# Mamba selective-scan layer followed by a mixture-of-experts layer with top-k routing

A Trainium2 kernel in raw Bass, and a series of changes to it. Each change is traced through the code, then its result is given.

The kernel walks `B * HB` half sequences, and each half has `G` = 64 groups of two states over eight channel blocks of 128. In every group Act makes `decay`, Vector builds the input and scans it, Pool multiplies by C, and PE sums the states into `pY`. Slot tables place the other work of a half (projection, convolution, step size, gate, transposes, norm and router) at fixed groups, and slots that are negative or above 63 run it in an earlier or later half. A later part finds the top-k threshold by bits and applies the expert matrix in high and low parts. Ordering between engines comes from counted semaphores, with `n(b, o, K, k)` giving the running count for half `o` of batch `b`.

## The inputs

The reference program's inputs, by name, type and shape:

~~~text
x: float32 [4, 1024, 1024]
ctx_1024: float32 [4, 1024, 512]
g_xattn: float32 [1]
g_ffn: float32 [1]
L0_xattn_in_proj_w: float32 [1024, 512]
L0_xattn_conv_w: float32 [1024, 1, 4]
L0_xattn_conv_b: float32 [1024]
L0_xattn_x_proj_w: float32 [64, 1024]
L0_xattn_dt_proj_w: float32 [1024, 32]
L0_xattn_dt_proj_b: float32 [1024]
L0_xattn_A_log: float32 [1024, 16]
L0_xattn_D: float32 [1024]
L0_ffn_router_w: float32 [1024, 16]
L0_ffn_router_b: float32 [16]
L0_ffn_expert_w: float32 [1024, 1024]
L0_ffn_expert_b: float32 [1024]
~~~

## The kernel

This version passes the check below. Parts that the changes do not touch are left out, as marked.

~~~python
from contextlib import ExitStack
import numpy as np
import concourse.bass as bass
from concourse import mybir
ALU = mybir.AluOpType
ACT = mybir.ActivationFunctionType
AX = mybir.AxisListType
F32 = mybir.dt.float32
U32 = mybir.dt.uint32
F32R = mybir.dt.float32r
P = 128
B, L, D = 4, 1024, 1024
DM = 512
KC = DM // P
E = D // P
NS = 16
R = 32
TAPS = 4
HB = 2
T = L // HB
TT = T // P
NC = B * HB
NX = 16
TOPK = B * L // NX
EPS = 1e-5
GN = 2
GQ = NS // GN
G = E * GQ
NST = 4
BITS = 30
HALO = TAPS - 1
LOW_BITS = 12
IN_SLOT = [s - G for s in (1, 4, 8, 12, 16, 20, 24, 27)]
XIN_SLOT = [s + 7 for s in IN_SLOT]
CONV_SLOT = [s + 8 for s in IN_SLOT]
SILU_SLOT, XP_SLOT, LOW_SLOT = [40 - G], [s - G for s in (41, 42, 43, 44)], [50 - G]
DTP_SLOT = [-14] + [GQ * e - 16 for e in range(1, E)]
SP_SLOT = [GQ * e - 9 for e in range(E)]
REST_SLOT = [s + 1 for s in SP_SLOT]
DT_SLOT = [s + 2 for s in SP_SLOT]
DIAG_SLOT = [GQ * e + 4 for e in range(E)]
SKIP_SLOT = [GQ * e + 7 for e in range(E)]
SZ_SLOT = [10, 42]
Y_SLOT = [s + 5 for s in SKIP_SLOT]
YT_SLOT = [17, 22] + [s + 1 for s in Y_SLOT[2:]]
RES_SLOT = [s + 7 for s in YT_SLOT]
LN2_SLOT = [84 + 14 * t for t in range(TT)]
RS_SLOT = [s + 1 for s in LN2_SLOT]
XF_SLOT = [s + 6 for s in LN2_SLOT]
XFP_SLOT = [s + 7 * f + 1 for s in XF_SLOT for f in range(2)]
XFT_SLOT = [s + 6 for s in XFP_SLOT]
LG_SLOT = [s + 1 for s in XFT_SLOT]
SMI_SLOT, EXP_SLOT, SMO_SLOT = [LG_SLOT[-1] + 4], [LG_SLOT[-1] + 9], [LG_SLOT[-1] + 10]
def at(slots, g, began):
    return [(i, s // G) for i, s in enumerate(slots) if s % G == g and s // G <= began]
def n(b, o, K, k):
    return b * (HB * K) + (o * K + k)
def wait(eng, sem, value):
    if not (isinstance(value, int) and value <= 0):
        eng.wait_ge(sem, value)
def mamba_moe(nc, x, ctxT, g_xattn, g_ffn, winT, conv_w, conv_b, xpT, dtpT, dt_b, a_log, dvec,
              router_w, router_b, expert_w, expert_b, consts, row_masks, out):
    with ExitStack() as ctx:
        def sb(name, shape, dt=F32):
            return ctx.enter_context(nc.sbuf_tensor(name, shape, dt))
        def bank(name):
            return ctx.enter_context(nc.psum_tensor(name, [P, 512], F32))
        def sem(name):
            return ctx.enter_context(nc.semaphore(name))
        bc_dram = nc.dram_tensor("bc_scratch", [NC + 1, 2 * NS, T], F32, kind="Internal").ap()
        x2_dram = nc.dram_tensor("x2_scratch", [NC, P, TT, D], F32, kind="Internal").ap()
        xfT_dram = nc.dram_tensor("xfT_scratch", [NC, TT, P, E * P], F32, kind="Internal").ap()
# ... lines 73 to 96 left out
        u = [sb(f"u{i}", [P, E, T]) for i in range(2)]
        sp3 = sb("sp3", [P, 3, T])
        dt = [sb(f"dt{i}", [P, T]) for i in range(2)]
        dtu = [sb(f"dtu{i}", [P, T]) for i in range(2)]
        y = sb("y", [P, T])
        xpr = sb("xpr", [2 * R, T])
        decay = [sb(f"decay{i}", [P, GN, T]) for i in range(2)]
        states = [sb(f"states{i}", [P, GN, T]) for i in range(2)]
        carry = sb("carry", [P, E, NS])
        xr = [sb(f"xr{i}", [P, D]) for i in range(2)]
        xfT = sb("xfT", [P, E // 2, P])
        stats = [sb(f"stats{i}", [P, TT, 2, 6]) for i in range(2)]
        mv1 = sb("mv1", [P, B, E, 2])
        ve1 = sb("ve1", [P, B, E])
# ... lines 111 to 125 left out
        with ExitStack() as scan:
            def scan_sb(name, shape):
                return scan.enter_context(nc.sbuf_tensor(name, shape, F32))
            bbc = scan_sb("bbc", [P, NS, T])
            cbc = scan_sb("cbc", [P, NS, T])
            decay += [scan_sb(f"decay{i}", [P, GN, T]) for i in range(2, NST)]
            states += [scan_sb(f"states{i}", [P, GN, T]) for i in range(2, NST)]
        whi = sb("whi", [P, E, D], F32R)
        wlo = sb("wlo", [P, E, D], F32R)
# ... lines 135 to 211 left out
        NW = 11
        EXP_LN = "natural_log_exp_and_others"
        def state_of(o, g):
            return states[g % NST]
        def tiles_of(t):
            return [t[:, 2 * i:2 * i + 2, :].rearrange("p s t -> p (s t)") for i in range(t.shape[1] // 2)]
# ... lines 218 to 220 left out
        def eT(e):
            return slice(e * P, (e + 1) * P)
# ... lines 223 to 241 left out
        def _(sp):
            def w(dst, src):
                sp.dma_start(dst, src).then_inc(s_w, 16)
            def load_ctx(b, o):
                wait(sp, s_in, n(b, o, E, 0))
                sp.dma_start(ctx_sb[:], ctxT[b * HB + o]).then_inc(s_ctx, 16)
            def load_win(b, o, j):
                wait(sp, s_in, n(b, o, E, j - 1))
                sp.dma_start(win[j % 2][:], winT[j]).then_inc(s_win[j % 2], 16)
            def store_x2(b, o):
                wait(sp, s_x2, n(b, o, E, E))
                sp.dma_start(x2_dram[b * HB + o], xt[:]).then_inc(s_x2w, 16)
            def load_dtp(b, o, e):
                wait(sp, s_dtm, n(b, o, E, e - 1))
                sp.dma_start(dtp[e % 2][:], dtpT[e]).then_inc(s_dtp[e % 2], 16)
            def load_gate(b, o, part):
                wait(sp, s_y, n(b, o, E, part * (E // 2)))
                h = o % HB
                src = x_rows[b + o // HB].rearrange("(e p) d -> p e d", p=P)[
                    :, part * (E // 2):(part + 1) * (E // 2), h * T:(h + 1) * T]
                sp.dma_start(sz[:], src).then_inc(s_zx, 16)
            def load_stage(j, part):
                for t in range(part * 2, part * 2 + 2):
                    k = j * TT + t
                    sp.dma_start(stage[k], x_rows[k // E, (k % E) * P:(k % E + 1) * P, :]).then_inc(s_stage[j], 16)
            def load_x(b, o):
                wait(sp, s_x2w, n(b, o, 16, 0))
                sp.dma_start(xt[:], x[b * HB + o].rearrange("(t p) d -> p t d", p=P)).then_inc(s_x, 16)
            def load_xr(b, o, t):
                wait(sp, s_xfp, n(b, o, 2 * TT, 2 * (t - 1)))
                sp.dma_start(xr[t % 2][:], x2_dram[b * HB + o, :, t, :]).then_inc(s_xr[t % 2], 16)
            def store_xfT(b, o, f):
                wait(sp, s_xfT, n(b, o, 2 * TT, f + 1))
                half_of = slice((f % 2) * 512, (f % 2 + 1) * 512)
                sp.dma_start(xfT_dram[b * HB + o, f // 2, :, half_of], xfT[:].rearrange("p k t -> p (k t)")).then_inc(s_xfw, 16)
            def store_bc(b, o):
                wait(sp, s_low, n(b, o, 1, 1))
                sp.dma_start(bc_dram[b * HB + o], xpr[R:2 * R, :]).then_inc(s_bcw, 16)
                wait(sp, s_bcw, n(b, o, 16, 16))
            def load_bc(b, o, q):
                wait(sp, s_hc, n(b, o - 1, G, (E - 1) * GQ + q + 1))
                for k, dst in ((0, bbc), (NS, cbc)):
                    src = bc_dram[b * HB + o, k + GN * q:k + GN * (q + 1), :].rearrange("s t -> (s t)")
                    src = src.rearrange("(a f) -> a f", a=1).broadcast_to([P, GN * T])
                    sp.dma_start(dst[:, GN * q:GN * (q + 1), :].rearrange("p s t -> p (s t)"), src) \
                        .then_inc(s_bcq[q], 16)
            WIN_SLOT = [IN_SLOT[j] - G + 1 for j in (E - 2, E - 1)] + [IN_SLOT[j] + 1 for j in range(E - 2)]
            GATE_SLOT = [s - 6 for s in SZ_SLOT]
            ST_SLOT = [9 + G]
            LX_SLOT = [9]
            XR_SLOT = [9 + G] * 2 + [XFP_SLOT[1] + 1, XFP_SLOT[3] + 1]
            XFW_SLOT = [s + 1 for s in XFT_SLOT]
            CTX_SLOT = [IN_SLOT[-1] - G + 1]
            BC_SLOT = [LOW_SLOT[0] + 1]
            DTW_SLOT = [DTP_SLOT[e] - 15 for e in range(E)]
            BCQ_SLOT = [q - GQ for q in range(GQ)]
# ... lines 298 to 318 left out
            def half(b, o, began):
                for g in range(G):
                    side(b, o, g, began)
# ... lines 322 to 351 left out
            def load_w(k):
                wait(sp, s_lo, k - 3)
                sp.dma_start(wraw[k % 4], expert_w[k * P:(k + 1) * P, :]).then_inc(s_wr[k % 4], 16)
# ... lines 355 to 361 left out
            load_xr(B, -1, 1)
            sp.wait_ge(s_dt, n(B, 0, E, 1))
            sp.wait_ge(s_sp, n(B, 0, E, 2))
            for q in range(GQ):
# ... lines 366 to 380 left out
            def load_tile(c, t, k):
                wait(sp, s_lo, k + (E - (TT - 1)) if not isinstance(c, int) or c else 0)
                sp.dma_start(lt[t], xfT_dram[c, t]).then_inc(s_lx[t], 16)
                wait(sp, s_o, k - (TT - 1))
                sp.dma_start(x2t[t], x2_dram[c, :, t, :]).then_inc(s_l2[t], 16)
            def store_tile(c, t, k):
                sp.wait_ge(s_o, k + 1)
                sp.dma_start(out[c, t * P:(t + 1) * P, :], ot[t]).then_inc(s_out[t], 16)
# ... lines 389 to 399 left out
        def _(pe):
            def inproj(b, o, j, part):
                ks = range(part * (KC // 2), (part + 1) * (KC // 2))
                if part == 0:
                    inproj_waits(b, o, j)
                for k in ks:
                    mm = pe.matmul(pA[j % 2][:], win[j % 2][:, k, :], ctx_sb[:, k, :], start=(k == 0), stop=(k == KC - 1))
                if part == 1:
                    mm.then_inc(s_in, 1)
            def inproj_waits(b, o, j):
                wait(pe, s_ctx, n(b, o, 16, 16))
                wait(pe, s_win[j % 2], n(b, o, 16 * E // 2, 16 * (j // 2 + 1)))
                wait(pe, s_xin, n(b, o, E, j - 1))
                if j == 0:
                    wait(pe, s_low, n(b, o, 1, 0))
            def xproj(b, o, part):
                if part == 0:
                    wait(pe, s_u, n(b, o, 1, 1))
                    wait(pe, s_xin, n(b, o, E, E))
                for e in range(part * 2, part * 2 + 2):
                    mm = pe.matmul(pA[0][0:2 * R, :], xp[:, e, :], u[o % 2][:, e, :], start=(e == 0), stop=(e == E - 1))
                if part == 3:
                    mm.then_inc(s_xp, 1)
            def dtproj(b, o, e):
                wait(pe, s_low, n(b, o, 1, 1))
                wait(pe, s_dtp[e % 2], n(b, o, 16 * E // 2, 16 * (e // 2 + 1)))
                wait(pe, s_sp, n(b, o, E, e))
                pe.matmul(pD[:], dtp[e % 2][:], xpr[0:R, :], start=True, stop=True).then_inc(s_dtm, 1)
            def sum_states(b, o, g):
                e = g // GQ
                wait(pe, s_hc, n(b, o, G, g + 1))
                if g % GQ == 0:
                    wait(pe, s_y, n(b, o, E, e - 1))
                for i in range(GN):
                    mm = pe.matmul(pY[e % 2][:], ident, state_of(o, g)[:, i, :],
                                   start=(g % GQ == 0 and i == 0), stop=False)
                    mm.then_inc(s_ns, 1)
            def add_skip(b, o, e):
                wait(pe, s_diag, n(b, o, E, e + 1))
                pe.matmul(pY[e % 2][:], ddiag[e % 2][:], u[o % 2][:, e, :], start=False, stop=True).then_inc(s_skip, 1)
            def turn_y(b, o, e):
                wait(pe, s_y, n(b, o, E, e + 1))
                wait(pe, s_x2, n(b, o, E, e))
                if e == 0:
                    wait(pe, s_x, n(b, o, 16, 16))
                pe.matmul(pT[:].rearrange("p (t d) -> p t d", t=TT), ident, xt[:, :, eT(e)], start=True, stop=False)
                for t in range(TT):
                    mm = pe.matmul(pT[:, eT(t)], y[:, eT(t)], tgid[:], start=False, stop=(t == TT - 1))
                mm.then_inc(s_yT, 1)
            def turn_xf(b, o, f):
                t = f // 2
                wait(pe, s_xf, n(b, o, TT, t + 1))
                wait(pe, s_xfT, n(b, o, 2 * TT, f))
                for k in range(4):
                    mm = pe.transpose(pF[:, eT(k)], xr[t % 2][:, eT(4 * (f % 2) + k)], ident)
                mm.then_inc(s_xfp, 1)
            def logits(b, o, f):
                t = f // 2
                wait(pe, s_xfT, n(b, o, 2 * TT, f + 1))
                if f == 0:
                    wait(pe, s_sm, n(b, o - 1, 6, 1))
                for k in range(4):
                    mm = pe.matmul(pL[:, t * NX:(t + 1) * NX], xfT[:, k, :], rw[:, 4 * (f % 2) + k, :],
                                   start=(f % 2 == 0 and k == 0), stop=(f % 2 == 1 and k == 3))
                mm.then_inc(s_lgm, 1)
            def side(b, o, g, began):
# ... lines 466 to 469 left out
                for j, k in at([s + 1 for s in IN_SLOT], g, began):
                    inproj(b, o - k, j, 1)
                for i, k in at(XP_SLOT, g, began):
                    xproj(b, o - k, i)
                for e, k in at(DTP_SLOT, g, began):
                    dtproj(b, o - k, e)
                late(b, o, g, began)
            def late(b, o, g, began, least=0):
                for e, k in at(YT_SLOT, g, began):
                    if k >= least:
                        turn_y(b, o - k, e)
                for f, k in at(XFP_SLOT, g, began):
                    if k >= least:
                        turn_xf(b, o - k, f)
                for t, k in at(LG_SLOT, g, began):
                    if k >= least:
                        logits(b, o - k, t)
            def half(b, o, began):
                for g in range(G):
                    sum_states(b, o, g)
                    side(b, o, g, began)
# ... lines 491 to 547 left out
        def _(act):
            def xin_ready(b, o, j):
                wait(act, s_in, n(b, o, E, j + 1))
                wait(act, s_cv, n(b, o, HALO * E, HALO * (j - 1)))
                if j == 0:
                    wait(act, s_skip, n(b, o - 2, E, E))
                first = o % HB == 0
                nc.scalar.copy(xin[j % 2][:, 0:HALO], zero3[:] if first else halo[:, j, :])
                nc.scalar.copy(xin[j % 2][:, HALO:], pA[j % 2][:])
                if first:
                    nc.scalar.copy(halo[:, j, :], pA[j % 2][:, T - HALO:T])
                nc.scalar.activation(u[o % 2][:, j, :], pA[j % 2][:], ACT.Identity, bias=cb[:, j:j + 1],
                                     scale=cw[:, j, HALO:HALO + 1]).then_inc(s_xin, 1)
            def silu_u(b, o):
                wait(act, s_cv, n(b, o, HALO * E, HALO * E))
                uu = u[o % 2][:].rearrange("p e t -> p (e t)")
                nc.scalar.activation(uu, uu, ACT.Silu).then_inc(s_u, 1)
                nc.scalar.preload_act_table_set(EXP_LN)
            def low(b, o):
                wait(act, s_xp, n(b, o, 1, 1))
                wait(act, s_dtm, n(b, o, E, 0))
                wait(act, s_bcw, n(b, o, 16, 0))
                nc.scalar.copy(xpr[:], pA[0][0:2 * R, :]).then_inc(s_low, 1)
            def softplus(b, o, e):
                k = n(b, o, 2 * E, 2 * e)
                wait(act, s_dtm, n(b, o, E, e + 1))
                wait(act, s_dt, n(b, o, E, e))
                bias = dtb[:, e:e + 1]
                nc.scalar.activation(sp3[:, 0, :], pD[:], ACT.Abs, bias=bias).then_inc(s_spa, 1)
                act.wait_ge(s_spa, k + 1)
                nc.scalar.activation(sp3[:, 0, :], sp3[:, 0, :], ACT.Exp, scale=-1.0).then_inc(s_spa, 1)
                act.wait_ge(s_spa, k + 2)
                nc.scalar.activation(sp3[:, 1, :], sp3[:, 0, :], ACT.Identity, bias=1.0)
                nc.scalar.activation(sp3[:, 2, :], sp3[:, 0, :], ACT.Ln, bias=1.0)
                nc.scalar.activation(dt[e % 2][:], pD[:], ACT.Relu, bias=bias).then_inc(s_sp, 1)
            def decays(b, o, g):
                e, q = divmod(g, GQ)
                if q == 0:
                    wait(act, s_dt, n(b, o, E, e + 1))
                wait(act, s_scan, n(b, o, G, g - (NST - 1)))
                for i in range(GN):
                    s = e * NS + q * GN + i
                    a = nc.scalar.activation(decay[g % NST][:, i, :], dt[e % 2][:], ACT.Exp, scale=an[:, s:s + 1])
                a.then_inc(s_dec, 1)
            def diagonal(b, o, e):
                wait(act, s_skip, n(b, o, E, e - 1))
                nc.scalar.activation(ddiag[e % 2][:], ident, ACT.Copy, scale=dv[:, e:e + 1]).then_inc(s_diag, 1)
            def residual(b, o, e):
                wait(act, s_yT, n(b, o, E, e + 1))
                nc.scalar.copy(xt[:, :, eT(e)], pT[:].rearrange("p (t d) -> p t d", t=TT)).then_inc(s_x2, 1)
            def norm_x2(b, o, t):
                wait(act, s_rs2, n(b, o, TT, t + 1))
                nc.scalar.activation(xr[t % 2][:], xr[t % 2][:], ACT.Identity, bias=nb2[:, t:t + 1],
                                     scale=rs2[:, t:t + 1]).then_inc(s_xf, 1)
            def xfT_out(b, o, f):
                t = f // 2
                wait(act, s_xfp, n(b, o, 2 * TT, f + 1))
                wait(act, s_lgm, n(b, o, 2 * TT, f))
                wait(act, s_xfw, n(b, o, 16 * 2 * TT, 16 * f))
                nc.scalar.copy(xfT[:].rearrange("p k t -> p (k t)"), pF[:]) \
                    .then_inc(s_xfT, 1)
            def gate_silu(b, o, part):
                if part == 0:
                    wait(act, s_cur, n(b, o, 1, 1))
                wait(act, s_zx, n(b, o, 32, 16 * (part + 1)))
                for i in range(E // 2):
                    e = part * (E // 2) + i
                    nc.scalar.activation(sz[:, i, :], sz[:, i, :], ACT.Silu, bias=cur[:, 1, e:e + 1],
                                         scale=cur[:, 0, e:e + 1]).then_inc(s_sz, 1)
                nc.scalar.preload_act_table_set(EXP_LN)
            def router_exp(b, o):
                wait(act, s_sm, n(b, o, 6, 3))
                nc.scalar.activation(lg[:], lg[:], ACT.Exp).then_inc(s_ex, 1)
            def late(b, o, g, began, least=0):
                for e, k in at(RES_SLOT, g, began):
                    if k >= least:
                        residual(b, o - k, e)
                for f, k in at(XFT_SLOT, g, began):
                    if k >= least:
                        xfT_out(b, o - k, f)
                for t, k in at(XF_SLOT, g, began):
                    if k >= least:
                        norm_x2(b, o - k, t)
                for _, k in at(EXP_SLOT, g, began):
                    if k >= least:
                        router_exp(b, o - k)
            def half(b, o, began):
                for g in range(G):
                    decays(b, o, g)
                    for e, k in at(DIAG_SLOT, g, began):
                        diagonal(b, o - k, e)
                    for j, k in at(XIN_SLOT, g, began):
                        xin_ready(b, o - k, j)
                    for _, k in at(SILU_SLOT, g, began):
                        silu_u(b, o - k)
                    for _, k in at(LOW_SLOT, g, began):
                        low(b, o - k)
                    for e, k in at(SP_SLOT, g, began):
                        softplus(b, o - k, e)
                    for part, k in at(SZ_SLOT, g, began):
                        gate_silu(b, o - k, part)
                    late(b, o, g, began)
            act.wait_ge(s_w, 16 * NW)
            nc.scalar.activation(al[:], al[:], ACT.Exp).then_inc(s_c, 1)
            nc.scalar.activation(tg[:], gg[:], ACT.Tanh).then_inc(s_c, 1)
            nc.scalar.preload_act_table_set(EXP_LN)
            act.wait_ge(s_c, 6)
            for j in range(E):
                xin_ready(0, 0, j)
# ... lines 657 to 660 left out
            for h in range(HB):
                half(0, h, h)
            with act.Fori(1, B) as b:
                for h in range(HB):
                    half(b, h, 2)
            def high_w(k):
                act.wait_ge(s_cut, k + 1)
                nc.scalar.copy(whi[:, k, :], cut[k % 2]).then_inc(s_hi, 1)
            def high_tile(t, k):
                act.wait_ge(s_cut, k + (E + 1))
                wait(act, s_mm, k - 1)
                nc.scalar.copy(thi[t % 2][:], cut[t % 2]).then_inc(s_hi, 1)
            for h in range(HB):
# ... lines 674 to 679 left out
            for t in range(TT):
                high_tile(t, t)
            with act.Fori(1, NC) as c:
                for t in range(TT):
                    high_tile(t, c * TT + t)
        @block.vector
        def _(dve):
            def conv(b, o, j, i):
                if i == 0:
                    wait(dve, s_xin, n(b, o, E, j + 1))
                else:
                    dve.wait_ge(s_cv, n(b, o, HALO * E, HALO * j + i))
                nc.vector.scalar_tensor_tensor(out=u[o % 2][:, j, :], in0=xin[j % 2][:, i:i + T],
                                               scalar=cw[:, j, i:i + 1], in1=u[o % 2][:, j, :],
                                               op0=ALU.mult, op1=ALU.add).then_inc(s_cv, 1)
            def log1p_rest(b, o, e):
                wait(dve, s_sp, n(b, o, E, e + 1))
                nc.vector.scalar_tensor_tensor(out=sp3[:, 1, :], in0=sp3[:, 1, :], scalar=-1.0, in1=sp3[:, 0, :],
                                               op0=ALU.add, op1=ALU.subtract).then_inc(s_e1, 1)
            def input_of(b, o, g, i):
                e, q = divmod(g, GQ)
                if i == 0:
                    if q == 0:
                        wait(dve, s_dt, n(b, o, E, e + 1))
                    if e == 0:
                        wait(dve, s_bcq[q], n(b, o, 32, 32))
                wait(dve, s_ns, n(b, o, GN * G, GN * (g - NST) + i + 1))
                nc.vector.tensor_tensor(state_of(o, g)[:, i, :], dtu[e % 2][:], bbc[:, GN * q + i, :], ALU.mult) \
                    .then_inc(s_dbu, 1)
            def keep_carry(b, o, g):
                e, q = divmod(g, GQ)
                dve.wait_ge(s_scan, n(b, o, G, g + 1))
                nc.vector.tensor_copy(carry[:, e, q * GN:(q + 1) * GN], state_of(o, g)[:, :, T - 1]).then_inc(s_carry, 1)
            def group(b, o, g):
                e, q = divmod(g, GQ)
                input_of(b, o, g, 0)
                if g and o % HB == 0:
                    keep_carry(b, o, g - 1)
                elif g == 0 and o % HB == 1:
                    keep_carry(b, o - 1, G - 1)
                for i in range(1, GN):
                    input_of(b, o, g, i)
                st = state_of(o, g)
                for i in range(GN):
                    dve.wait_ge(s_dbu, n(b, o, GN * G, GN * g + i + 1))
                    if i == 0:
                        wait(dve, s_dec, n(b, o, G, g + 1))
                    s = q * GN + i
                    sc = nc.vector.tensor_tensor_scan(st[:, i, :], decay[g % NST][:, i, :], st[:, i, :],
                                                      0.0 if o % HB == 0 else carry[:, e, s:s + 1],
                                                      ALU.mult, ALU.add)
                sc.then_inc(s_scan, 1)
            def y_out(b, o, e):
                wait(dve, s_skip, n(b, o, E, e + 1))
                wait(dve, s_sz, n(b, o, E, e + 1))
                wait(dve, s_yT, n(b, o, E, e))
                nc.vector.tensor_tensor(y[:], pY[e % 2][:], sz[:, e % (E // 2), :], ALU.mult).then_inc(s_y, 1)
            def ln1_stats(j):
                if j >= 2:
                    dve.wait_ge(s_ln1, 2 * (j - 1))
                dve.wait_ge(s_stage[j], 16 * TT)
                for t in range(TT):
                    for i in range(2):
                        z = nc.vector.bn_stats(stats[j % 2][:, t, i, :], stage[j * TT + t][:, i * 512:(i + 1) * 512])
                z.then_inc(s_ln1, 1)
                dve.wait_ge(s_ln1, 2 * j + 1)
                for t in range(TT):
                    k = j * TT + t
                    z = nc.vector.bn_aggr(mv1[:, k // E, k % E, :], stats[j % 2][:, t, :, :].rearrange("p a s -> p (a s)"))
                z.then_inc(s_ln1, 1)
            def ln1_bias():
                dve.wait_ge(s_rs1, 1)
                nc.vector.scalar_tensor_tensor(out=ln1[:, :, 1, :], in0=mv1[:, :, :, 0], scalar=-1.0, in1=ln1[:, :, 0, :],
                                               op0=ALU.mult, op1=ALU.mult).then_inc(s_ln1b, 1)
                dve.wait_ge(s_ln1b, 2)
            def row_ln1(b, o):
                wait(dve, s_sz, n(b, o, E, 0))
                nc.vector.tensor_scalar(cur[:], ln1[:, b, :, :], 1.0, None, ALU.mult).then_inc(s_cur, 1)
            def ln2_stats(b, o, t):
                k = n(b, o, 3 * TT, 3 * t)
                wait(dve, s_xr[t % 2], n(b, o, 16 * TT // 2, 16 * (t // 2 + 1)))
                for i in range(2):
                    z = nc.vector.bn_stats(stats[0][:, t, i, :], xr[t % 2][:, i * 512:(i + 1) * 512])
                z.then_inc(s_bn, 1)
                dve.wait_ge(s_bn, k + 1)
                nc.vector.memset(small[:, 15:16], 0.0)
                nc.vector.bn_aggr(mv2[:, t, :], stats[0][:, t, :, :].rearrange("p a s -> p (a s)")).then_inc(s_bn, 1)
                dve.wait_ge(s_bn, k + 2)
                nc.vector.tensor_scalar(nm2[:, t:t + 1], mv2[:, t, 0:1], -1.0, None, ALU.mult)
                nc.vector.tensor_scalar(ve2[:, t:t + 1], mv2[:, t, 1:2], EPS, None, ALU.add).then_inc(s_bn, 1)
            def softmax_in(b, o):
                wait(dve, s_lgm, n(b, o, 2 * TT, 2 * TT))
                nc.vector.tensor_tensor(lg[:], pL[:, 0:TT * NX].rearrange("p (t s) -> p t s", t=TT), rb[:], ALU.add) \
                    .then_inc(s_sm, 1)
                dve.wait_ge(s_sm, n(b, o, 6, 1))
                nc.vector.tensor_reduce(mx[:], lg[:], AX.X, ALU.max).then_inc(s_sm, 1)
                dve.wait_ge(s_sm, n(b, o, 6, 2))
                nc.vector.tensor_tensor(lg[:], lg[:], mx[:].rearrange("p (t a) -> p t a", a=1).broadcast_to([P, TT, NX]),
                                        ALU.subtract).then_inc(s_sm, 1)
            def softmax_out(b, o):
                wait(dve, s_ex, n(b, o, 1, 1))
                nc.vector.tensor_reduce(sm[:], lg[:], AX.X, ALU.add).then_inc(s_sm, 1)
                dve.wait_ge(s_sm, n(b, o, 6, 4))
                nc.vector.reciprocal(rc[:], sm[:]).then_inc(s_sm, 1)
                dve.wait_ge(s_sm, n(b, o, 6, 5))
                nc.vector.tensor_tensor(S_tok[:, :, b * HB + o, :], lg[:],
                                        rc[:].rearrange("p (t a) -> p t a", a=1).broadcast_to([P, TT, NX]),
                                        ALU.mult).then_inc(s_sm, 1)
            def late(b, o, g, began, least=0):
                for e, k in at(Y_SLOT, g, began):
                    if k >= least:
                        y_out(b, o - k, e)
                for t, k in at(LN2_SLOT, g, began):
                    if k >= least:
                        ln2_stats(b, o - k, t)
                for _, k in at(SMI_SLOT, g, began):
                    if k >= least:
                        softmax_in(b, o - k)
                for _, k in at(SMO_SLOT, g, began):
                    if k >= least:
                        softmax_out(b, o - k)
            def half(b, o, began):
                for g in range(G):
                    group(b, o, g)
                    for i in range(HALO):
                        for j, k in at([s + i for s in CONV_SLOT], g, began):
                            conv(b, o - k, j, i)
                    for e, k in at(REST_SLOT, g, began):
                        log1p_rest(b, o - k, e)
                    late(b, o, g, began)
                    if g == 4:
                        if not began:
                            ln1_bias()
                        row_ln1(b, o)
            nc.vector.memset(zero3[:], 0.0).then_inc(s_c, 1)
            nc.vector.memset(mhalf[:], -0.5).then_inc(s_c, 1)
            dve.wait_ge(s_w, 16 * NW)
            dve.wait_ge(s_c, 4)
            nc.vector.tensor_scalar(an[:], al[:], -1.0, None, ALU.mult).then_inc(s_c, 1)
            nc.vector.tensor_scalar(tgid[:], ident, tg[:, 0:1], None, ALU.mult).then_inc(s_c, 1)
            for j in range(E):
                for i in range(HALO):
                    conv(0, 0, j, i)
                if j % 2:
                    ln1_stats(j // 2)
            for j in range(E // 2, E - 1):
                ln1_stats(j)
            log1p_rest(0, 0, 0)
            ln1_stats(E - 1)
            dve.wait_ge(s_ln1, 2 * E)
            nc.vector.tensor_scalar(ve1[:], mv1[:, :, :, 1], EPS, None, ALU.add).then_inc(s_ln1b, 1)
            for h in range(HB):
                half(0, h, h)
            with dve.Fori(1, B) as b:
                for h in range(HB):
                    half(b, h, 2)
            def high_bits(dst, src):
                return nc.vector.tensor_scalar(dst.bitcast(U32), src.bitcast(U32), LOW_BITS, LOW_BITS,
                                               ALU.logical_shift_right, ALU.logical_shift_left)
            def cut_w(k):
                dve.wait_ge(s_wr[k % 4], 16 * (k // 4 + 1))
                if k == 0:
                    dve.wait_ge(s_ctx, n(B, 1, 16, 16))
                wait(dve, s_hi, k - 1)
                wait(dve, s_lo, k - 1)
                high_bits(cut[k % 2], wraw[k % 4]).then_inc(s_cut, 1)
            def cut_tile(t, k, cc):
                dve.wait_ge(s_lx[t], (cc + 1) * 16)
                dve.wait_ge(s_hi, k + (E - 1))
                dve.wait_ge(s_lo, k + (E - 1))
                high_bits(cut[t % 2], lt[t]).then_inc(s_cut, 1)
            for h in range(HB):
                for g in range(G):
                    late(B, h, g, 2, h + 1)
                    for t, k in at(LN2_SLOT, g, 2):
                        if k == h + 1:
                            cut_w(2 * t)
                            cut_w(2 * t + 1)
            thr, bit, cand, step = (bits[:, i:i + 1] for i in range(4))
            dve.wait_ge(s_srt, 1)
            dve.wait_ge(s_ns, n(B, 0, GN * G, 0))
            for t in range(TT - 1):
                cut_tile(t, t, 0)
# ... lines 863 to 866 left out
            with dve.Fori(0, BITS) as i:
                dve.wait_ge(s_b, i * 4 + 2)
                nc.vector.tensor_tensor(cand, thr, bit, ALU.bitwise_or).then_inc(s_b, 1)
                dve.wait_ge(s_b, i * 4 + 3)
                nc.vector.tensor_scalar(junk, srt, cand.bitcast(F32), 0.0, ALU.is_ge, ALU.add,
                                        accum_out=small[:, 0:1]).then_inc(s_b, 1)
                dve.wait_ge(s_cnt, i + 1)
                nc.vector.scalar_tensor_tensor(out=step, in0=pD[:, 0:1], scalar=float(TOPK), in1=bit,
                                               op0=ALU.is_ge, op1=ALU.mult).then_inc(s_b, 1)
                dve.wait_ge(s_b, i * 4 + 5)
                nc.vector.tensor_scalar(bit, bit, 1, None, ALU.logical_shift_right)
                nc.vector.tensor_tensor(thr, thr, step, ALU.bitwise_or).then_inc(s_b, 1)
            dve.wait_ge(s_b, BITS * 4 + 2)
            thf = thr.bitcast(F32)
            nc.vector.tensor_scalar(gtm, srt, thf, 0.0, ALU.is_gt, ALU.add, accum_out=small[:, 1:2])
            nc.vector.tensor_scalar(eqm, srt, thf, None, ALU.is_equal).then_inc(s_sel, 1)
            dve.wait_ge(s_sel, 1)
            nc.vector.tensor_tensor_scan(cum, ones, eqm, 0.0, ALU.mult, ALU.add).then_inc(s_sel, 2)
            dve.wait_ge(s_sp2, 1)
            nc.vector.tensor_scalar(small[:, 3:4], pD[:, 2:3], -1.0, float(TOPK), ALU.mult, ALU.add).then_inc(s_sel, 1)
            dve.wait_ge(s_sel, 4)
            nc.vector.tensor_tensor(small[:, 4:5], small[:, 3:4], pD[:, 4:5], ALU.subtract).then_inc(s_sel, 1)
            dve.wait_ge(s_sel, 5)
            nc.vector.scalar_tensor_tensor(out=sele, in0=cum, scalar=small[:, 4:5], in1=eqm,
                                           op0=ALU.is_le, op1=ALU.mult).then_inc(s_sel, 1)
            dve.wait_ge(s_sel, 6)
            nc.vector.tensor_tensor(sele, sele, gtm, ALU.add).then_inc(s_sel, 1)
            dve.wait_ge(s_sel, 7)
            nc.vector.tensor_tensor(sele, sele, srt, ALU.mult).then_inc(s_sel, 1)
            dve.wait_ge(s_sp2, 2)
            nc.vector.tensor_scalar(coef[:], pL[:, 0:TT * NC].rearrange("p (t c) -> p t c", t=TT), tg[:, 1:2], None,
                                    ALU.mult).then_inc(s_sel, 1)
            dve.wait_ge(s_sel, 9)
            dve.wait_ge(s_big, 16)
            def finish(t, k, cc):
                dve.wait_ge(s_mm, k + 1)
                wait(dve, s_out[t], cc * 16)
                for hh in range(2):
                    z = nc.vector.tensor_tensor(ot[t][:, hh * 512:(hh + 1) * 512], pC[t][hh][:],
                                                ebias[:, hh * 512:(hh + 1) * 512], ALU.add)
                z.then_inc(s_o1, 1)
                dve.wait_ge(s_o1, k + 1)
                dve.wait_ge(s_l2[t], (cc + 1) * 16)
                nc.vector.scalar_tensor_tensor(out=ot[t], in0=ot[t], scalar=coef[:, t, cc:cc + 1] if isinstance(cc, int)
                                               else coef[:, t, bass.ds(cc, 1)], in1=x2t[t],
                                               op0=ALU.mult, op1=ALU.add).then_inc(s_o, 1)
            cut_tile(TT - 1, TT - 1, 0)
            finish(0, 0, 0)
            with dve.Fori(1, NC) as c:
                for t in range(TT):
                    cut_tile(t, c * TT + t, c)
                    if t < TT - 1:
                        finish(t + 1, (c - 1) * TT + (t + 1), c - 1)
                    else:
                        finish(0, c * TT, c)
            for t in range(1, TT):
                finish(t, (NC - 1) * TT + t, NC - 1)
        @block.gpsimd
        def _(pool):
            def dt_block(b, o, e):
                k = n(b, o, 2 * E, 2 * e)
                wait(pool, s_e1, n(b, o, E, e + 1))
                nc.gpsimd.tensor_tensor(sp3[:, 2, :], sp3[:, 2, :], sp3[:, 1, :], ALU.subtract).then_inc(s_pc, 1)
                pool.wait_ge(s_pc, k + 1)
                nc.gpsimd.tensor_tensor(dt[e % 2][:], dt[e % 2][:], sp3[:, 2, :], ALU.add).then_inc(s_pc, 1)
                pool.wait_ge(s_pc, k + 2)
                wait(pool, s_dbu, n(b, o, GN * G, GN * GQ * (e - 1)))
                nc.gpsimd.tensor_tensor(dtu[e % 2][:], dt[e % 2][:], u[o % 2][:, e, :], ALU.mult).then_inc(s_dt, 1)
            def times_c(b, o, g):
                e, q = divmod(g, GQ)
                if e == 0:
                    wait(pool, s_bcq[q], n(b, o, 32, 32))
                if o % HB == 0:
                    wait(pool, s_carry, b * G + (g + 1))
                else:
                    wait(pool, s_scan, n(b, o, G, g + 1))
                st = state_of(o, g)
                nc.gpsimd.tensor_tensor(st[:], st[:], cbc[:, GN * q:GN * (q + 1), :], ALU.mult).then_inc(s_hc, 1)
            def rstd2(b, o, t):
                wait(pool, s_bn, n(b, o, 3 * TT, 3 * t + 3))
                nc.gpsimd.tensor_tensor(rs2[:, t:t + 1], ve2[:, t:t + 1], mhalf[:, 0, 0:1], ALU.pow).then_inc(s_pr, 1)
                pool.wait_ge(s_pr, n(b, o, TT, t + 1))
                nc.gpsimd.tensor_tensor(nb2[:, t:t + 1], nm2[:, t:t + 1], rs2[:, t:t + 1], ALU.mult).then_inc(s_rs2, 1)
            def late(b, o, g, began, least=0):
                for t, k in at(RS_SLOT, g, began):
                    if k >= least:
                        rstd2(b, o - k, t)
            def half(b, o, began):
                for g in range(G):
                    times_c(b, o, g)
                    for e, k in at(DT_SLOT, g, began):
                        dt_block(b, o - k, e)
                    late(b, o, g, began)
            pool.wait_ge(s_c, 5)
            dt_block(0, 0, 0)
            pool.wait_ge(s_ln1b, 1)
            nc.gpsimd.tensor_tensor(ln1[:, :, 0, :], ve1[:], mhalf[:], ALU.pow).then_inc(s_rs1, 1)
            for h in range(HB):
                half(0, h, h)
            with pool.Fori(1, B) as b:
                for h in range(HB):
                    half(b, h, 2)
            def low_w(k):
                pool.wait_ge(s_cut, k + 1)
                nc.gpsimd.tensor_tensor(wlo[:, k, :], wraw[k % 4], cut[k % 2], ALU.subtract).then_inc(s_lo, 1)
            def low_tile(t, k):
                pool.wait_ge(s_cut, k + (E + 1))
                wait(pool, s_mm, k - 1)
                nc.gpsimd.tensor_tensor(tlo[t % 2][:], lt[t], cut[t % 2], ALU.subtract).then_inc(s_lo, 1)
            for h in range(HB):
                for g in range(G):
                    late(B, h, g, 2, h + 1)
                    for t, k in at(RS_SLOT, g, 2):
                        if k == h + 1:
                            low_w(2 * t)
                            low_w(2 * t + 1)
            for t in range(TT):
                low_tile(t, t)
            with pool.Fori(1, NC) as c:
                for t in range(TT):
                    low_tile(t, c * TT + t)
def _row_masks():
    seg, ex = np.arange(P) // NX, np.arange(P) % NX
    same = ex[:, None] == ex[None, :]
    early = same & (seg[:, None] < seg[None, :])
    of = seg[:, None] == np.arange(NC)[None, :]
    return np.concatenate([same, early, of], axis=1).astype(np.float32)
def by_block(w):
    return np.moveaxis(w.reshape(E, P, *w.shape[1:]), 0, 1)
def kernel(**inputs):
# ... lines 997 to 1022 left out
    args = [nc.dram_tensor(f"in_{k}", v.shape, mybir.dt.from_np(v.dtype), kind="ExternalInput").ap()
            for k, v in arrays.items()]
    o = nc.dram_tensor("out", (NC, T, D), F32, kind="ExternalOutput").ap()
# ... lines 1026 to 1029 left out
~~~

## The check

Each version is built for the chip and then run in the instruction-level simulator with its race detector on. The run must end, and the outputs must be finite and agree with the reference within bounds. A version can fail by a data race (a PSUM bank conflict among them), a semaphore race, a deadlock, NaN or inf, wrong values, a read of memory that it has not written, or a refusal by the build. The simulator fills memory that was never written with NaN and refuses most reads of bytes that still belong to an earlier tile.

## Change 1, to the kernel above

~~~diff
--- before.py
+++ after.py
@@ -30,11 +30,11 @@
 BITS = 30
 HALO = TAPS - 1
 LOW_BITS = 12
-IN_SLOT = [s - G for s in (1, 4, 8, 12, 16, 20, 24, 27)]
+IN_SLOT = [s - G for s in (1, 4, 8, 11, 14, 18, 21, 25)]
 XIN_SLOT = [s + 7 for s in IN_SLOT]
 CONV_SLOT = [s + 8 for s in IN_SLOT]
-SILU_SLOT, XP_SLOT, LOW_SLOT = [40 - G], [s - G for s in (41, 42, 43, 44)], [50 - G]
-DTP_SLOT = [-14] + [GQ * e - 16 for e in range(1, E)]
+SILU_SLOT, XP_SLOT, LOW_SLOT = [37 - G], [s - G for s in (38, 39, 40, 41)], [47 - G]
+DTP_SLOT = [GQ * e - 16 for e in range(E)]
 SP_SLOT = [GQ * e - 9 for e in range(E)]
 REST_SLOT = [s + 1 for s in SP_SLOT]
 DT_SLOT = [s + 2 for s in SP_SLOT]
~~~

The change moves the slots of `inproj`, `xin_ready` and `conv` closer together, brings `silu_u`, `xproj` and `low` three slots forward, and puts the first `dtproj` at slot -16. Two things are to be checked: whether every `s_xin` wait in `inproj` is met by an `xin_ready` that needs nothing later from that queue, and whether `dtproj` still reads `xpr` and `dtp` and writes `pD` only when each is ready.

`inproj_waits` asks `s_xin` for `j - 1`, so block `j` needs `xin_ready(j - 2)`. Modulo `G`, `IN_SLOT` is 1, 4, 8, 11, 14, 18, 21, 25 and `XIN_SLOT` 8, 11, 15, 18, 21, 25, 28, 32. Blocks 2, 3, 5, 6, 7 meet their partner at the same slot. Block 4, at PE slot 14, waits for Act slot 15, where `decays` asks for 12 scans; `sum_states` of group 14, called ahead of `side`, already needed scan 14. `xin_ready(2)` then asks for `s_in` 3, from PE slot 9, and `s_cv` 3, from taps at Vector slots 9 to 11. Blocks 3, 4, 5 use PE slots 12, 15, 19 and taps ending at 14, 18, 21. Nothing later on PE is needed.

`dtproj(0)` stands at PE slot 48. `low`, at Act slot 47, needs `s_xp` from PE slot 41, the earlier `store_bc` and all eight earlier `dtproj`, the last at slot 40, so `xpr` is free and then filled. `DTW_SLOT[0]` becomes -31, SP slot 33, and `load_dtp` waits for `dtproj(6)` of slot 32, the last reader of `dtp[0]`. `s_sp` covers `softplus(7)` at Act slot 47, the last reader of `pD`.

Verdict: it passes the check.

Result: the version passed the check.

## Change 2, to the kernel above

~~~diff
--- before.py
+++ after.py
@@ -36,8 +36,8 @@
 SILU_SLOT, XP_SLOT, LOW_SLOT = [40 - G], [s - G for s in (41, 42, 43, 44)], [50 - G]
 DTP_SLOT = [-14] + [GQ * e - 16 for e in range(1, E)]
 SP_SLOT = [GQ * e - 9 for e in range(E)]
-REST_SLOT = [s + 1 for s in SP_SLOT]
-DT_SLOT = [s + 2 for s in SP_SLOT]
+REST_SLOT = [s - 1 for s in SP_SLOT]
+DT_SLOT = [s for s in SP_SLOT]
 DIAG_SLOT = [GQ * e + 4 for e in range(E)]
 SKIP_SLOT = [GQ * e + 7 for e in range(E)]
 SZ_SLOT = [10, 42]
@@ -571,7 +571,7 @@
             def softplus(b, o, e):
                 k = n(b, o, 2 * E, 2 * e)
                 wait(act, s_dtm, n(b, o, E, e + 1))
-                wait(act, s_dt, n(b, o, E, e))
+                wait(act, s_pc, n(b, o, 2 * E, 2 * e))
                 bias = dtb[:, e:e + 1]
                 nc.scalar.activation(sp3[:, 0, :], pD[:], ACT.Abs, bias=bias).then_inc(s_spa, 1)
                 act.wait_ge(s_spa, k + 1)
@@ -583,7 +583,7 @@
             def decays(b, o, g):
                 e, q = divmod(g, GQ)
                 if q == 0:
-                    wait(act, s_dt, n(b, o, E, e + 1))
+                    wait(act, s_pc, n(b, o, 2 * E, 2 * (e + 1)))
                 wait(act, s_scan, n(b, o, G, g - (NST - 1)))
                 for i in range(GN):
                     s = e * NS + q * GN + i
@@ -703,7 +703,7 @@
                         wait(dve, s_dt, n(b, o, E, e + 1))
                     if e == 0:
                         wait(dve, s_bcq[q], n(b, o, 32, 32))
-                wait(dve, s_ns, n(b, o, GN * G, GN * (g - NST) + i + 1))
+                    wait(dve, s_ns, n(b, o, G, g - (NST - 1)))
                 nc.vector.tensor_tensor(state_of(o, g)[:, i, :], dtu[e % 2][:], bbc[:, GN * q + i, :], ALU.mult) \
                     .then_inc(s_dbu, 1)
             def keep_carry(b, o, g):
@@ -737,10 +737,10 @@
             def ln1_stats(j):
                 if j >= 2:
                     dve.wait_ge(s_ln1, 2 * (j - 1))
-                dve.wait_ge(s_stage[j], 16 * TT)
                 for t in range(TT):
+                    dve.wait_ge(s_stage[t], 16 * (j + 1))
                     for i in range(2):
-                        z = nc.vector.bn_stats(stats[j % 2][:, t, i, :], stage[j * TT + t][:, i * 512:(i + 1) * 512])
+                        z = nc.vector.bn_stats(stats[j % 2][:, t, i, :], stage[t][:, i * 512:(i + 1) * 512])
                 z.then_inc(s_ln1, 1)
                 dve.wait_ge(s_ln1, 2 * j + 1)
                 for t in range(TT):
@@ -828,6 +828,7 @@
             ln1_stats(E - 1)
             dve.wait_ge(s_ln1, 2 * E)
             nc.vector.tensor_scalar(ve1[:], mv1[:, :, :, 1], EPS, None, ALU.add).then_inc(s_ln1b, 1)
+            log1p_rest(0, 0, 1)
             for h in range(HB):
                 half(0, h, h)
             with dve.Fori(1, B) as b:
@@ -923,15 +924,18 @@
                 finish(t, (NC - 1) * TT + t, NC - 1)
         @block.gpsimd
         def _(pool):
-            def dt_block(b, o, e):
+            def dt_block(b, o, e, step):
                 k = n(b, o, 2 * E, 2 * e)
-                wait(pool, s_e1, n(b, o, E, e + 1))
-                nc.gpsimd.tensor_tensor(sp3[:, 2, :], sp3[:, 2, :], sp3[:, 1, :], ALU.subtract).then_inc(s_pc, 1)
-                pool.wait_ge(s_pc, k + 1)
-                nc.gpsimd.tensor_tensor(dt[e % 2][:], dt[e % 2][:], sp3[:, 2, :], ALU.add).then_inc(s_pc, 1)
-                pool.wait_ge(s_pc, k + 2)
-                wait(pool, s_dbu, n(b, o, GN * G, GN * GQ * (e - 1)))
-                nc.gpsimd.tensor_tensor(dtu[e % 2][:], dt[e % 2][:], u[o % 2][:, e, :], ALU.mult).then_inc(s_dt, 1)
+                if step == 0:
+                    wait(pool, s_e1, n(b, o, E, e + 1))
+                    nc.gpsimd.tensor_tensor(sp3[:, 2, :], sp3[:, 2, :], sp3[:, 1, :], ALU.subtract).then_inc(s_pc, 1)
+                elif step == 1:
+                    pool.wait_ge(s_pc, k + 1)
+                    nc.gpsimd.tensor_tensor(dt[e % 2][:], dt[e % 2][:], sp3[:, 2, :], ALU.add).then_inc(s_pc, 1)
+                else:
+                    pool.wait_ge(s_pc, k + 2)
+                    wait(pool, s_dbu, n(b, o, GN * G, GN * GQ * (e - 1)))
+                    nc.gpsimd.tensor_tensor(dtu[e % 2][:], dt[e % 2][:], u[o % 2][:, e, :], ALU.mult).then_inc(s_dt, 1)
             def times_c(b, o, g):
                 e, q = divmod(g, GQ)
                 if e == 0:
@@ -954,13 +958,16 @@
             def half(b, o, began):
                 for g in range(G):
                     times_c(b, o, g)
-                    for e, k in at(DT_SLOT, g, began):
-                        dt_block(b, o - k, e)
+                    for step in range(3):
+                        for e, k in at([s + step for s in DT_SLOT], g, began):
+                            dt_block(b, o - k, e, step)
                     late(b, o, g, began)
             pool.wait_ge(s_c, 5)
-            dt_block(0, 0, 0)
+            for step in range(3):
+                dt_block(0, 0, 0, step)
             pool.wait_ge(s_ln1b, 1)
             nc.gpsimd.tensor_tensor(ln1[:, :, 0, :], ve1[:], mhalf[:], ALU.pow).then_inc(s_rs1, 1)
+            dt_block(0, 0, 1, 0)
             for h in range(HB):
                 half(0, h, h)
             with pool.Fori(1, B) as b:
~~~

The change splits `dt_block` into three slotted steps with earlier `log1p_rest`, uses `s_pc` in `softplus` and `decays`, waits on `s_ns` once per group, and makes `ln1_stats` read `stage[t]` behind `s_stage[t]`. Two things are to be checked: whether the `s_ns` value in `input_of` covers all `sum_states` reads of the reused state, and whether `load_stage` fills the tiles and reaches the `s_stage` counts that `ln1_stats` expects.

`sum_states` raises `s_ns` at each `mm`, twice per group. `input_of` now asks once, for `n(b, o, G, g - (NST - 1))`: in the first half, 1 at group 4, which rewrites `states[0]`. Group 0 reads that tile with two matmuls, so count 1 covers only the first; group 5 asks for 2 while it rewrites `states[1]`, and that is still group 0. The value is too low. Groups 0 to 3 ask for nothing, though, and every `half` follows the `ln1_stats` calls on Vector, so the second place is met first.

`load_stage(j, part)` copies into `stage[k]` with `k = j * TT + t`, and each copy adds 16 to `s_stage[j]`. Four copies, of `stage[0]` to `stage[3]`, thus carry `s_stage[0]` to 64. `ln1_stats(0)` asks `s_stage[0]` for 16 and reads `stage[0]`. The Trainium skill's page "DMA: Bandwidth & Descriptors" states that copies in flight on one semaphore can fill each other's count. Another tile's copy may supply the 16 while `stage[0]` is still arriving: the wait does not name its copy.

Verdict: it fails with a semaphore race.

Result: the version failed with a semaphore race.

~~~text
SemaphoreRace: DVE (I-6138) waits for semaphore $147 stage0_in >= 16, which can be met by SP (I-68) (incremented it to 16) and also by SP (I-71) (incremented it to 64): on hardware the wait may pass after either.
~~~

## Change 3, to the kernel above

~~~diff
--- before.py
+++ after.py
@@ -36,8 +36,8 @@
 SILU_SLOT, XP_SLOT, LOW_SLOT = [40 - G], [s - G for s in (41, 42, 43, 44)], [50 - G]
 DTP_SLOT = [-14] + [GQ * e - 16 for e in range(1, E)]
 SP_SLOT = [GQ * e - 9 for e in range(E)]
-REST_SLOT = [s + 1 for s in SP_SLOT]
-DT_SLOT = [s + 2 for s in SP_SLOT]
+REST_SLOT = [s - 1 for s in SP_SLOT]
+DT_SLOT = [s for s in SP_SLOT]
 DIAG_SLOT = [GQ * e + 4 for e in range(E)]
 SKIP_SLOT = [GQ * e + 7 for e in range(E)]
 SZ_SLOT = [10, 42]
@@ -571,7 +571,7 @@
             def softplus(b, o, e):
                 k = n(b, o, 2 * E, 2 * e)
                 wait(act, s_dtm, n(b, o, E, e + 1))
-                wait(act, s_dt, n(b, o, E, e))
+                wait(act, s_pc, n(b, o, 2 * E, 2 * e))
                 bias = dtb[:, e:e + 1]
                 nc.scalar.activation(sp3[:, 0, :], pD[:], ACT.Abs, bias=bias).then_inc(s_spa, 1)
                 act.wait_ge(s_spa, k + 1)
@@ -583,7 +583,7 @@
             def decays(b, o, g):
                 e, q = divmod(g, GQ)
                 if q == 0:
-                    wait(act, s_dt, n(b, o, E, e + 1))
+                    wait(act, s_pc, n(b, o, 2 * E, 2 * (e + 1)))
                 wait(act, s_scan, n(b, o, G, g - (NST - 1)))
                 for i in range(GN):
                     s = e * NS + q * GN + i
@@ -828,6 +828,7 @@
             ln1_stats(E - 1)
             dve.wait_ge(s_ln1, 2 * E)
             nc.vector.tensor_scalar(ve1[:], mv1[:, :, :, 1], EPS, None, ALU.add).then_inc(s_ln1b, 1)
+            log1p_rest(0, 0, 1)
             for h in range(HB):
                 half(0, h, h)
             with dve.Fori(1, B) as b:
@@ -923,15 +924,18 @@
                 finish(t, (NC - 1) * TT + t, NC - 1)
         @block.gpsimd
         def _(pool):
-            def dt_block(b, o, e):
+            def dt_block(b, o, e, step):
                 k = n(b, o, 2 * E, 2 * e)
-                wait(pool, s_e1, n(b, o, E, e + 1))
-                nc.gpsimd.tensor_tensor(sp3[:, 2, :], sp3[:, 2, :], sp3[:, 1, :], ALU.subtract).then_inc(s_pc, 1)
-                pool.wait_ge(s_pc, k + 1)
-                nc.gpsimd.tensor_tensor(dt[e % 2][:], dt[e % 2][:], sp3[:, 2, :], ALU.add).then_inc(s_pc, 1)
-                pool.wait_ge(s_pc, k + 2)
-                wait(pool, s_dbu, n(b, o, GN * G, GN * GQ * (e - 1)))
-                nc.gpsimd.tensor_tensor(dtu[e % 2][:], dt[e % 2][:], u[o % 2][:, e, :], ALU.mult).then_inc(s_dt, 1)
+                if step == 0:
+                    wait(pool, s_e1, n(b, o, E, e + 1))
+                    nc.gpsimd.tensor_tensor(sp3[:, 2, :], sp3[:, 2, :], sp3[:, 1, :], ALU.subtract).then_inc(s_pc, 1)
+                elif step == 1:
+                    pool.wait_ge(s_pc, k + 1)
+                    nc.gpsimd.tensor_tensor(dt[e % 2][:], dt[e % 2][:], sp3[:, 2, :], ALU.add).then_inc(s_pc, 1)
+                else:
+                    pool.wait_ge(s_pc, k + 2)
+                    wait(pool, s_dbu, n(b, o, GN * G, GN * GQ * (e - 1)))
+                    nc.gpsimd.tensor_tensor(dtu[e % 2][:], dt[e % 2][:], u[o % 2][:, e, :], ALU.mult).then_inc(s_dt, 1)
             def times_c(b, o, g):
                 e, q = divmod(g, GQ)
                 if e == 0:
@@ -954,13 +958,16 @@
             def half(b, o, began):
                 for g in range(G):
                     times_c(b, o, g)
-                    for e, k in at(DT_SLOT, g, began):
-                        dt_block(b, o - k, e)
+                    for step in range(3):
+                        for e, k in at([s + step for s in DT_SLOT], g, began):
+                            dt_block(b, o - k, e, step)
                     late(b, o, g, began)
             pool.wait_ge(s_c, 5)
-            dt_block(0, 0, 0)
+            for step in range(3):
+                dt_block(0, 0, 0, step)
             pool.wait_ge(s_ln1b, 1)
             nc.gpsimd.tensor_tensor(ln1[:, :, 0, :], ve1[:], mhalf[:], ALU.pow).then_inc(s_rs1, 1)
+            dt_block(0, 0, 1, 0)
             for h in range(HB):
                 half(0, h, h)
             with pool.Fori(1, B) as b:
~~~

The change runs `log1p_rest` two slots earlier, spreads `dt_block` over three slots with part of block 1 in the prologue, and makes `softplus` and `decays` wait on `s_pc`. Two things are to be checked: whether `softplus` overwrites `sp3` and `dt[e % 2]` only after all their readers, the `dtu` product included, and whether `log1p_rest`, placed one slot before `softplus`, can always receive its `s_sp` count.

`softplus(e)` writes all three rows of `sp3` and `dt[e % 2]` after `s_pc` reaches `2 * e`. Steps 0 and 1 each raise `s_pc`, so step 1 of block e-1 has finished. Step 0 waited for `s_e1`, hence for `log1p_rest(e-1)`; rows 0, 1 and 2 have no reader left. The earlier users of `dt[e % 2]` belong to block e-2. Its last `decays`, group 8e-9, is called ahead of `softplus` in the same slot, and `softplus` waits for `s_spa`, raised by Act itself after that `decays`, before it writes `dt[e % 2]`. That `decays` asks for 8e-12 scans, which include group 8e-16, whose `input_of` waited for the `dtu` product of block e-2.

`log1p_rest(e)` stands at Vector slot 8e-10, `softplus(e)` at Act slot 8e-9. The 8e-12 scans are issued before, since `half` calls `group` first. At Act slots 15, 23, 31 `xin_ready` needs taps ending at Vector slots 11, 18, 26. Step 1 of block e-1 is at Pool slot 8e-16. In the prologue `softplus(0, 0, 1)` needs `s_pc` 2, which Pool raises before its `s_ln1b` wait.

Verdict: it passes the check.

Result: the version passed the check.

## Change 4, on top of change 3

~~~diff
--- before.py
+++ after.py
@@ -571,7 +571,7 @@
             def softplus(b, o, e):
                 k = n(b, o, 2 * E, 2 * e)
                 wait(act, s_dtm, n(b, o, E, e + 1))
-                wait(act, s_pc, n(b, o, 2 * E, 2 * e))
+                wait(act, s_dt, n(b, o, E, e))
                 bias = dtb[:, e:e + 1]
                 nc.scalar.activation(sp3[:, 0, :], pD[:], ACT.Abs, bias=bias).then_inc(s_spa, 1)
                 act.wait_ge(s_spa, k + 1)
~~~

The change makes `softplus` wait for `s_dt` at the count of `e` finished blocks, where it waited for `s_pc` at two counts per block. Two things are to be checked: whether that `s_dt` count covers every earlier reader of `sp3` and `dt[e % 2]`, and whether the third step of `dt_block` can always raise `s_dt` without needing anything behind this `softplus`, in the prologue as in the loop.

Only the third step of `dt_block` raises `s_dt`, so count `e` means that block e-1 has finished its `dtu` product. That step waited for `s_pc` at `k + 2`, so step 1 has read row 2 of `sp3`; step 1 waited for step 0, which reads rows 1 and 2 and waited for `s_e1` from `log1p_rest`, the reader of rows 0 and 1. For `dt[e % 2]`, the product of block e-2 is count e-1, already below `e`. The `decays` of block e-2 end at group 8e-9, called ahead of `softplus(e)` on Act, and the `s_spa` waits in `softplus(e)` before it writes `dt[e % 2]` cover them. Every reader is covered.

The third step of block e-1 stands at Pool slot 8e-15, `softplus(e)` at Act slot 8e-9. `times_c` of group 8e-15 needs, in an even half, the carry saved inside Vector group 8e-14. Vector first waits for `softplus(e)` at slot 8e-10. The `s_dbu` count, `16(e-2)`, ends at group 8e-17. In the prologue `softplus(0, 0, 1)` asks for 1: Pool runs all three steps of block 0 before its `s_ln1b` wait, with an `s_dbu` value of -16, which `wait` drops. No circle closes.

Verdict: it passes the check.

Result: the version passed the check.

## Change 5, on top of change 3

~~~diff
--- before.py
+++ after.py
@@ -583,7 +583,7 @@
             def decays(b, o, g):
                 e, q = divmod(g, GQ)
                 if q == 0:
-                    wait(act, s_pc, n(b, o, 2 * E, 2 * (e + 1)))
+                    wait(act, s_dt, n(b, o, E, e + 1))
                 wait(act, s_scan, n(b, o, G, g - (NST - 1)))
                 for i in range(GN):
                     s = e * NS + q * GN + i
~~~

The change makes `decays` wait, at the first group of each block, for `s_dt` at `e + 1` blocks, where it waited for `s_pc` at two counts per block. Two things are to be checked: whether the third step of `dt_block`, with its `s_dbu` wait, can always finish without needing these `decays`, and whether `dt[e % 2]` holds its final value from that `s_dt` count until the last `decays` read.

The third step of block `e` stands at Pool slot 8e-7, and the `decays` that wait for it at Act slot 8e. Pool passes `times_c` of group 8e-7 first, which in an even half needs the carry saved inside Vector group 8e-6; that takes scans, and so `decays`, only through group 8e-7. The step's `s_dbu` count, `16(e-1)`, ends at group 8e-9. Steps 0 and 1, at Pool slots 8e-9 and 8e-8, go back to `log1p_rest(e)` at Vector slot 8e-10 and `softplus(e)` at Act slot 8e-9. Nothing at Act slot 8e or behind is needed. In the first half block 0 is finished in Pool's prologue, with `s_dbu` at -16 dropped by `wait`.

Step 1 writes `dt[e % 2]` last; step 2 waits for `s_pc` at `k + 2`, only reads it, and raises `s_dt`. The next writer is `softplus(e+2)`, at Act slot 8e+7. `half` calls `decays` of group 8e+7, the block's last, before it, and `softplus` waits for `s_spa`, raised by Act itself after that `decays`, before it writes `dt[e % 2]`. The value holds through every read.

Verdict: it passes the check.

Result: the version passed the check.
